# Shifted-window Swin transformer block: attention, projection, MLP and residuals

A Trainium2 kernel in raw Bass, and a series of changes to it. Each change is traced through the code, then its result is given.

The kernel takes 128 groups of 512 tokens through layer norm, shifted-window attention, projection, a second layer norm and a two-layer MLP, with loops pipelined across groups. The sync engine moves x and the output by DMA; PE does matmuls and transposes; the scalar engine does copies, Exp and Gelu; the vector engine does statistics, softmax reductions and residuals; gpsimd does rstd, softmax scaling and the low halves of the hidden tiles. The operands of the QKV and MLP matmuls are split into high and low F32R parts, whose products are accumulated in PSUM. PSUM is held as two four-bank tensors, `scores` and `ring`; in `ring` 24 named tiles take the four banks in rotation. All ordering between engines comes from counted semaphores; apart from those of the set-up and `passed`, which no engine waits for, each is waited for at a value computed from the group number.

## The inputs

The reference program's inputs, by name, type and shape:

~~~text
x: float32 [16, 64, 64, 192]
L0_conv_g1: float32 [192]
L0_conv_b1: float32 [192]
L0_conv_w_qkv: float32 [192, 576]
L0_conv_b_qkv: float32 [576]
L0_conv_rel_pos: float32 [6, 15, 15]
L0_conv_w_proj: float32 [192, 192]
L0_conv_b_proj: float32 [192]
L0_conv_g2: float32 [192]
L0_conv_b2: float32 [192]
L0_conv_w_mlp1: float32 [192, 768]
L0_conv_b_mlp1: float32 [768]
L0_conv_w_mlp2: float32 [768, 192]
L0_conv_b_mlp2: float32 [192]
~~~

## The kernel

This version passes the check below.

~~~python
from contextlib import ExitStack
import numpy as np
import concourse.bass as bass
from concourse import mybir
F32 = mybir.dt.float32
F32R = mybir.dt.float32r
ALU = mybir.AluOpType
ACT = mybir.ActivationFunctionType
AX_X = mybir.AxisListType.X
P = 128
B, H, W, C = 16, 64, 64, 192
HEADS, HD, WIN = 6, 32, 8
SHIFT = WIN // 2
WT = WIN * WIN
NWIN = W // WIN
T = WIN * W
NT = T // P
G = B * H // WIN
GPI = H // WIN
CB = C - P
HID = 4 * C
NH1 = HID // P
EPS = 1e-5
QSCALE = HD ** -0.5
MASKED = -1e30
HEAD_SETS = (slice(0, 4), slice(4, 6))
def swin_block(nc, x, wqkv, bqkv, ln, rel, mask, wproj, bproj, w1, b1, w2, b2, ident, out):
    with ExitStack() as ctx:
        def sb(name, shape, dt=F32):
            return ctx.enter_context(nc.sbuf_tensor(name, shape, dt))
        def sem(name):
            return ctx.enter_context(nc.semaphore(name))
        scores = ctx.enter_context(nc.psum_tensor("scores", [P, 4, 512], F32))
        ring = ctx.enter_context(nc.psum_tensor("ring", [P, 4, 512], F32))
        PT0, PT1, TA2, TB2 = [scores[:, i, :] for i in range(4)]
        (PV0, PV1, TA1, TB1, PJ0, PJ1, QK0, QK1, QK2, V0, V1, V2, V3, Y0, Y1, Y2, Y3,
         H0, H1, H2, H3, PT2, H4, H5) = [ring[:, i % 4, :] for i in range(24)]
        qk_bank, v_bank, y_bank = (QK0, QK1, QK2), (V0, V1, V2, V3), (Y0, Y1, Y2, Y3)
        hid_bank, pt_bank, pj_bank = (H0, H1, H2, H3, H4, H5), (PT0, PT1, PT2), (PJ0, PJ1)
        eye = sb("eye", [P, P])
        raw_qkv = sb("raw_qkv", [P, 2, 3 * C])
        raw_w1 = sb("raw_w1", [P, 2, HID])
        lncol = sb("lncol", [P, 8])
        qkv_w = sb("qkv_w", [P, 2, 2, 3 * C], F32R)
        qkv_hi, qkv_lo = qkv_w[:, :, 0, :], qkv_w[:, :, 1, :]
        w1_hi = sb("w1_hi", [P, 2, HID], F32R)
        w1_lo = sb("w1_lo", [P, 2, HID], F32R)
        raw_w2 = sb("raw_w2", [P, NH1, C])
        w2_w = sb("w2_w", [P, NH1, 2, C], F32R)
        wp = sb("wp", [P, 2, C])
        bqkv_col = sb("bqkv_col", [P, 5])
        bias_qkv = sb("bias_qkv", [P, 5])
        b1_col = sb("b1_col", [P, NH1])
        bias_hid = sb("bias_hid", [P, NH1])
        bproj_all = sb("bproj_all", [P, C])
        b2_all = sb("b2_all", [P, C])
        rel_sb = sb("rel_sb", [P, HEADS, 4 * WT])
        mask_sb = sb("mask_sb", [P, 2, 4 * WT])
        bias_att = sb("bias_att", [P, 2, HEADS, 4 * WT])
        mhalf = sb("mhalf", [P, NT])
        xin = sb("xin", [P, NT, C])
        xres = sb("xres", [P, NT, C])
        stats = sb("stats", [P, 2, NT, 6])
        mv = sb("mv", [P, 2, NT, 2])
        veps = sb("veps", [P, 2, NT])
        rstd = sb("rstd", [P, 2, NT])
        xn = sb("xn", [P, 2, NT, 2 * P])
        hA_hi = sb("hA_hi", [P, T], F32R)
        hA_lo = sb("hA_lo", [P, T], F32R)
        hB = sb("hB", [P, T], F32R)
        mA_hi = sb("mA_hi", [P, T], F32R)
        mA_lo = sb("mA_lo", [P, T], F32R)
        mB = sb("mB", [P, T], F32R)
        qT = sb("qT", [P, 2, T])
        kT = sb("kT", [P, 2, T])
        vt = sb("vt", [P, NT, C])
        prob = sb("prob", [P, HEADS, 4 * WT])
        pmax = sb("pmax", [P, HEADS * 4])
        psum_ = sb("psum_", [P, HEADS * 4])
        prec = sb("prec", [P, HEADS * 4])
        pT = sb("pT", [P, HEADS, NT, P])
        attT = sb("attT", [P, 2, T])
        x2 = sb("x2", [P, NT, C])
        x2b = sb("x2b", [P, NT, C])
        hid = sb("hid", [P, NH1, T])
        hid_hi = sb("hid_hi", [P, NH1, T], F32R)
        hid_lo = sb("hid_lo", [P, NH1, T], F32R)
        yt = sb("yt", [P, NT, C])
        consts_in = sem("consts_in")
        prep_w = sem("prep_w")
        prep_mm = sem("prep_mm")
        prep_bias = sem("prep_bias")
        prep_att = sem("prep_att")
        prep_half = sem("prep_half")
        passed = sem("passed")
        x_in = sem("x_in")
        ln_stats = [sem("ln1_stats"), sem("ln2_stats")]
        ln_mv = [sem("ln1_mv"), sem("ln2_mv")]
        ln_eps = [sem("ln1_eps"), sem("ln2_eps")]
        ln_rstd = [sem("ln1_rstd"), sem("ln2_rstd")]
        ln_norm = [sem("ln1_norm"), sem("ln2_norm")]
        ln_dup = [sem("ln1_dup"), sem("ln2_dup")]
        xres_set = sem("xres_set")
        x2b_set = sem("x2b_set")
        turned = [sem("turned1"), sem("turned2")]
        hi_set = [sem("hi1_set"), sem("hi2_set")]
        lo_set = [sem("lo1_set"), sem("lo2_set")]
        qk_mm = sem("qk_mm")
        qk_set = sem("qk_set")
        v_mm = sem("v_mm")
        v_part = sem("v_part")
        v_set = sem("v_set")
        s_mm = sem("s_mm")
        s_biased = sem("s_biased")
        s_max = sem("s_max")
        s_less = sem("s_less")
        p_exp = sem("p_exp")
        p_sum = sem("p_sum")
        p_rec = sem("p_rec")
        p_norm = sem("p_norm")
        pt_mm = sem("pt_mm")
        pt_set = [sem("pt_set0"), sem("pt_set1")]
        pt_zero = sem("pt_zero")
        pv_mm = sem("pv_mm")
        att_set = [sem("attA_set"), sem("attB_set")]
        proj_mm = sem("proj_mm")
        x2_set = sem("x2_set")
        hid_mm = sem("hid_mm")
        hid_set = sem("hid_set")
        hid_split = [sem("hid_hi_set"), sem("hid_lo_set")]
        y_mm = sem("y_mm")
        y_part = sem("y_part")
        y_set = sem("y_set")
        y_out = sem("y_out")
        half_rows = SHIFT * W
        x_halves = x.rearrange("b (r i) w c -> (b r) (i w) c", i=SHIFT)
        out_halves = out.rearrange("b (r i) w c -> (b r) (i w) c", i=SHIFT)
        tiles_of_half = half_rows // P
        def half_at(g, half):
            at = (g >> 3) * (2 * GPI) + ((2 * (g & 7) + 1 + half) & (2 * GPI - 1))
            return at if isinstance(g, int) else nc.s_assert_within(at, 0, 2 * GPI * B - 1)
        def after(eng, s, value):
            if isinstance(value, int) and value <= 0:
                return
            eng.wait_ge(s, value)
        def wait_alone(eng, s, value):
            eng.wait_ge(s, value)
            if not isinstance(value, int):
                eng.sem_inc(passed, 1)
        def ww_cols(ap):
            rows = ap.rearrange("p (i c) -> p i c", c=W)
            regular = rows[:, :, SHIFT:W - SHIFT].rearrange("p i (w j) -> p w i j", j=WIN)
            ends = rows.rearrange("p i (h j) -> p i h j", j=SHIFT)
            wrapped = ends[:, :, 0:2 * NWIN:2 * NWIN - 1, :]
            return regular, wrapped
        def win_cols(ap):
            wins = ap.rearrange("p (w i j) -> p w i j", w=NWIN, j=WIN)
            regular = wins[:, 0:NWIN - 1]
            wrapped = wins[:, NWIN - 1].rearrange("p i (h j) -> p i h j", j=SHIFT)
            return regular, wrapped
        block = ctx.enter_context(nc.Block())
        @block.sync
        def _(sp):
            def load(g):
                after(sp, ln_norm[0], g)
                after(sp, xres_set, g)
                for half in range(2):
                    sp.dma_start(
                        xin[:, half * tiles_of_half:(half + 1) * tiles_of_half, :],
                        x_halves[half_at(g, half)].rearrange("(t p) c -> p t c", p=P),
                    ).then_inc(x_in, 16)
            def store(g):
                for half in range(2):
                    at = half_at(g, half)
                    wait_alone(sp, y_set, NT * g + 2 * (half + 1))
                    sp.dma_start(
                        out_halves[at].rearrange("(t p) c -> p t c", p=P),
                        yt[:, half * tiles_of_half:(half + 1) * tiles_of_half, :],
                    ).then_inc(y_out, 16)
            load(0)
            for dst, src in (
                (lncol[:], ln), (raw_qkv[:], wqkv), (bqkv_col[:], bqkv), (eye[:], ident),
                (rel_sb[:], rel), (mask_sb[:], mask), (wp[:], wproj),
                (bproj_all[:], bproj.partition_broadcast(P)), (raw_w1[:], w1), (b1_col[:], b1),
                (raw_w2[:], w2), (b2_all[:], b2.partition_broadcast(P)),
            ):
                sp.dma_start(dst, src).then_inc(consts_in, 16)
            load(1)
            load(2)
            with sp.Fori(1, G - 2) as g:
                load(g + 2)
                store(g - 1)
            store(G - 3)
            store(G - 2)
            store(G - 1)
            sp.wait_ge(y_out, 32 * G)
        @block.tensor
        def _(pe):
            def mm(dst, lhs, rhs, first=True, last=True):
                return pe.matmul(dst, lhs, rhs, start=first, stop=last)
            def prep():
                pe.wait_ge(consts_in, 12 * 16)
                col = 0
                for m, (a, n, at) in enumerate(((0, P, 0), (P, P, 0), (2 * P, CB, 0), (2 * P + CB, CB, CB),
                                                (2 * C, P, 0), (2 * C + P, CB, 0))):
                    col = m if m < 3 else m - 1
                    dst = TA1[at:at + n, col:col + 1]
                    mm(dst, raw_qkv[:, 0, a:a + n], lncol[:, 2:3], True, False)
                    mm(dst, raw_qkv[0:CB, 1, a:a + n], lncol[0:CB, 3:4], False, True)
                for m in range(NH1):
                    dst = TB1[:, m:m + 1]
                    mm(dst, raw_w1[:, 0, m * P:(m + 1) * P], lncol[:, 6:7], True, False)
                    last = mm(dst, raw_w1[0:CB, 1, m * P:(m + 1) * P], lncol[0:CB, 7:8], False, True)
                last.then_inc(prep_mm, 1)
            def turn(g, n, bank_a, bank_b):
                pe.wait_ge(ln_dup[n], g + 1)
                for part, bank in ((0, bank_a), (1, bank_b)):
                    for t in range(NT):
                        last = pe.transpose(bank[:, t * P:(t + 1) * P],
                                            xn[:, n, t, part * P:(part + 1) * P], eye[:])
                    last.then_inc(turned[n], 1)
            def product(dst, w_hi, w_lo, m, a_hi, a_lo, b):
                cols = slice(m * P, (m + 1) * P)
                mm(dst, w_hi[:, 0, cols], a_hi, True, False)
                mm(dst, w_lo[:, 0, cols], a_hi, False, False)
                mm(dst, w_hi[:, 0, cols], a_lo, False, False)
                mm(dst, w_hi[:, 1, cols], b, False, False)
                return mm(dst, w_lo[:, 1, cols], b, False, True)
            def turn1(g):
                after(pe, hid_set, NH1 * (g - 1))
                turn(g, 0, TA1, TB1)
            def v_tile(t):
                cols, at = slice(2 * C, 3 * C), slice(t * P, (t + 1) * P)
                both = v_bank[t][:, 0:2 * C]
                mm(both, hA_hi[:, at], qkv_w[:, 0, :, cols], True, False)
                mm(both, hB[:, at], qkv_w[:, 1, :, cols], False, False)
                return mm(both[:, 0:C], hA_lo[:, at], qkv_hi[:, 0, cols], False, True)
            def score_part(heads, tt, w):
                for tp in range(2):
                    for h in heads:
                        ww = 4 * tt + 2 * tp + w
                        r = h % 4
                        rows = slice(HD * r, HD * (r + 1))
                        at = (h // 4) * 4 * WT + (2 * tt + w) * WT
                        last = mm(scores[WT * tp:WT * (tp + 1), r, at:at + WT],
                                  qT[rows, h // 4, ww * WT:(ww + 1) * WT],
                                  kT[rows, h // 4, ww * WT:(ww + 1) * WT])
                return last
            def front(g):
                pe.wait_ge(hi_set[0], 2 * g + 2)
                pe.wait_ge(lo_set[0], 2 * g + 2)
                for m in range(3):
                    if m == 2:
                        after(pe, x2_set, 2 * g - 1)
                    product(qk_bank[m], qkv_hi, qkv_lo, m, hA_hi[:], hA_lo[:], hB[:]).then_inc(qk_mm, 1)
                pe.wait_ge(qk_set, 3 * g + 2)
                after(pe, s_biased, 2 * g)
                for t in range(NT):
                    last = score_part((0, 1, 2, 3), t // 2, t % 2)
                    if t == NT - 1:
                        last.then_inc(s_mm, 1)
                        pe.wait_ge(qk_set, 3 * g + 3)
                    if t == 0:
                        after(pe, x2_set, 2 * g)
                    v_tile(t).then_inc(v_mm, 1)
            def front_end(g):
                pe.wait_ge(s_biased, 2 * g + 1)
                for t in range(NT):
                    last = score_part((4, 5), t // 2, t % 2)
                last.then_inc(s_mm, 1)
            def turn_probs(g):
                for n in range(3):
                    pe.wait_ge(p_norm, 2 * g + 1 + n // 2)
                    if n == 2:
                        after(pe, hid_set, NH1 * (g - 1) + 1)
                    for v in range(2):
                        for tt in range(2):
                            last = pe.transpose(
                                pt_bank[n][:, (2 * v + tt) * P:(2 * v + tt + 1) * P],
                                prob[:, 2 * n + v, tt * 2 * WT:(tt + 1) * 2 * WT], eye[:])
                    last.then_inc(pt_mm, 1)
            def back(g):
                for heads, n in ((range(4), 2), (range(4, HEADS), 3)):
                    pe.wait_ge(pt_set[0], 3 * g + n)
                    wait_alone(pe, pt_set[1], 3 * g + n)
                    if n == 2:
                        pe.wait_ge(v_set, NT * g + NT)
                        after(pe, hid_set, NH1 * (g - 1) + 4)
                    for t in range(NT):
                        for h in heads:
                            last = mm((PV0, PV1)[h // 4][HD * (h % 4):HD * (h % 4 + 1), t * P:(t + 1) * P],
                                      vt[:, t, h * HD:(h + 1) * HD], pT[:, h, t, :])
                    last.then_inc(pv_mm, 1)
            def project(g):
                for n in range(2):
                    for u in range(2):
                        t = slice((2 * n + u) * P, (2 * n + u + 1) * P)
                        dst = pj_bank[n][:, u * C:(u + 1) * C]
                        pe.wait_ge(att_set[0], g + 1)
                        mm(dst, attT[:, 0, t], wp[:, 0, :], True, False)
                        pe.wait_ge(att_set[1], g + 1)
                        last = mm(dst, attT[0:CB, 1, t], wp[0:CB, 1, :], False, True)
                    last.then_inc(proj_mm, 1)
            def y_tile(g, t):
                at = slice(t * P, (t + 1) * P)
                both = y_bank[t][:, 0:2 * C]
                pe.wait_ge(hid_split[0], NH1 * g + NH1)
                for m in range(NH1):
                    mm(both, hid_hi[:, m, at], w2_w[:, m, :, :], m == 0, False)
                pe.wait_ge(hid_split[1], NH1 * g + NH1)
                for m in range(NH1):
                    last = mm(both[:, 0:C], hid_lo[:, m, at], w2_w[:, m, 0, :], False, m == NH1 - 1)
                last.then_inc(y_mm, 1)
            def mlp2(g, front_ran):
                if not front_ran:
                    pe.wait_ge(x2_set, 2 * g + 4)
                for t in range(NT):
                    if t == NT - 1:
                        turn(g + 1, 1, TA2, TB2)
                    if front_ran:
                        pe.wait_ge(v_set, NT * g + 2 * NT + t + 1)
                    y_tile(g, t)
                    if front_ran and t == 0:
                        front_end(g + 2)
            def mlp1(g, woven):
                after(pe, y_set, NT * (g - 1) + 1)
                pe.wait_ge(hi_set[1], 2 * g + 1)
                cols = slice(0, P)
                mm(H0, w1_hi[:, 0, cols], mA_hi[:], True, False)
                mm(H0, w1_lo[:, 0, cols], mA_hi[:], False, False)
                pe.wait_ge(hi_set[1], 2 * g + 2)
                pe.wait_ge(lo_set[1], 2 * g + 1)
                mm(H0, w1_hi[:, 0, cols], mA_lo[:], False, False)
                pe.wait_ge(lo_set[1], 2 * g + 2)
                mm(H0, w1_hi[:, 1, cols], mB[:], False, False)
                mm(H0, w1_lo[:, 1, cols], mB[:], False, True).then_inc(hid_mm, 1)
                for m in range(1, NH1):
                    if m < NT:
                        after(pe, y_set, NT * (g - 1) + m + 1)
                    if m == 4:
                        if woven:
                            turn_probs(g + 1)
                    if m >= 4:
                        pe.wait_ge(hid_set, NH1 * g + m - 2)
                    product(hid_bank[m], w1_hi, w1_lo, m, mA_hi[:], mA_lo[:], mB[:]).then_inc(hid_mm, 1)
            prep()
            pe.wait_ge(prep_bias, 1)
            pe.wait_ge(prep_w, 1)
            turn1(0)
            front(0)
            front_end(0)
            turn_probs(0)
            back(0)
            turn1(1)
            project(0)
            front(1)
            front_end(1)
            pe.wait_ge(v_set, 2 * NT)
            turn(0, 1, TA2, TB2)
            mlp1(0, True)
            with pe.Fori(1, G - 1) as g:
                back(g)
                turn1(g + 1)
                project(g)
                front(g + 1)
                mlp2(g - 1, True)
                mlp1(g, True)
            back(G - 1)
            project(G - 1)
            mlp2(G - 2, False)
            mlp1(G - 1, False)
            for t in range(NT):
                y_tile(G - 1, t)
        @block.scalar
        def _(act):
            def copy_probs(g):
                for n in range(3):
                    act.wait_ge(pt_mm, 3 * g + 1 + n)
                    act.copy(pT[0:WT, 2 * n:2 * n + 2, :, 0:WT].rearrange("p h t q -> p (h t) q"),
                             pt_bank[n][0:WT, :].rearrange("p (x q) -> p x q", q=WT)).then_inc(pt_set[0], 1)
            def back(g):
                act.wait_ge(pv_mm, 2 * g + 2)
                for dst, src in zip(ww_cols(attT[0:CB, 1, :]), win_cols(PV1[0:CB, :])):
                    last = act.activation(dst, src, ACT.Identity, bias=bias_qkv[0:CB, 4:5])
                last.then_inc(att_set[1], 1)
            def front(g):
                for n, (bank, dst) in enumerate(((TA1, hA_hi), (TB1, hB))):
                    act.wait_ge(turned[0], 2 * g + 1 + n)
                    src_r, src_w = ww_cols(bank)
                    dst_r, dst_w = win_cols(dst[:])
                    act.copy(dst_r, src_r)
                    act.copy(dst_w, src_w).then_inc(hi_set[0], 1)
                for m in range(3):
                    act.wait_ge(qk_mm, 3 * g + 1 + m)
                    if m < 2:
                        act.activation((qT, kT)[m][:, 0, :], qk_bank[m], ACT.Identity,
                                       bias=bias_qkv[:, m:m + 1]).then_inc(qk_set, 1)
                    else:
                        act.activation(qT[0:CB, 1, :], qk_bank[m][0:CB, :], ACT.Identity,
                                       bias=bias_qkv[0:CB, m:m + 1])
                        act.activation(kT[0:CB, 1, :], qk_bank[m][CB:P, :], ACT.Identity,
                                       bias=bias_qkv[CB:P, m:m + 1]).then_inc(qk_set, 1)
                for t in range(NT):
                    act.wait_ge(v_mm, NT * g + 1 + t)
                    act.copy(vt[:, t, :], v_bank[t][:, 0:C]).then_inc(v_part, 1)
            def exps(g):
                for n, hs in enumerate(HEAD_SETS):
                    act.wait_ge(s_less, 2 * g + 1 + n)
                    act.activation(prob[:, hs], prob[:, hs], ACT.Exp).then_inc(p_exp, 1)
            def mlp1(g, woven):
                for n, (bank, dst) in enumerate(((TA2, mA_hi), (TB2, mB))):
                    act.wait_ge(turned[1], 2 * g + 1 + n)
                    act.copy(dst[:], bank).then_inc(hi_set[1], 1)
                after(act, y_mm, NT * g)
                def high(m):
                    act.wait_ge(hid_set, NH1 * g + m + 1)
                    act.copy(hid_hi[:, m, :], hid[:, m, :]).then_inc(hid_split[0], 1)
                for m in range(NH1):
                    if m == 4 and woven:
                        copy_probs(g + 1)
                    act.wait_ge(hid_mm, NH1 * g + 1 + m)
                    act.activation(hid[:, m, :], hid_bank[m], ACT.Gelu,
                                   bias=bias_hid[:, m:m + 1]).then_inc(hid_set, 1)
                    if m > 0:
                        high(m - 1)
                high(NH1 - 1)
            act.wait_ge(prep_bias, 1)
            act.wait_ge(pt_zero, 1)
            front(0)
            exps(0)
            copy_probs(0)
            back(0)
            front(1)
            exps(1)
            mlp1(0, True)
            with act.Fori(1, G - 1) as g:
                back(g)
                front(g + 1)
                exps(g + 1)
                mlp1(g, True)
            back(G - 1)
            mlp1(G - 1, False)
        @block.vector
        def _(dve):
            def prep():
                dve.memset(mhalf[:], -0.5).then_inc(prep_half, 1)
                dve.memset(pT[:].bitcast(mybir.dt.uint32), 0).then_inc(pt_zero, 1)
                dve.wait_ge(pt_zero, 1)
                dve.wait_ge(consts_in, 12 * 16)
                for n in range(2):
                    for a, b, s in ((0, P, QSCALE), (P, 2 * P, 1.0), (2 * P, 2 * P + CB, QSCALE),
                                    (2 * P + CB, 3 * C, 1.0)):
                        dve.tensor_scalar(qkv_hi[:, n, a:b], raw_qkv[:, n, a:b], lncol[:, n:n + 1], s,
                                          ALU.mult, ALU.mult)
                    dve.tensor_scalar(w1_hi[:, n, :], raw_w1[:, n, :], lncol[:, 4 + n:5 + n], None, ALU.mult)
                dve.tensor_copy(w2_w[:, :, 0, :], raw_w2[:])
                dve.wait_ge(prep_mm, 1)
                for n in range(2):
                    for a, b, s in ((0, P, QSCALE), (P, 2 * P, 1.0), (2 * P, 2 * P + CB, QSCALE),
                                    (2 * P + CB, 3 * C, 1.0)):
                        dve.tensor_scalar(raw_qkv[:, n, a:b], raw_qkv[:, n, a:b], lncol[:, n:n + 1], s,
                                          ALU.mult, ALU.mult)
                    last = dve.tensor_scalar(raw_w1[:, n, :], raw_w1[:, n, :], lncol[:, 4 + n:5 + n], None,
                                             ALU.mult)
                last.then_inc(prep_w, 1)
                dve.wait_ge(prep_w, 1)
                dve.tensor_tensor(qkv_lo[:], raw_qkv[:], qkv_hi[:], ALU.subtract)
                dve.tensor_tensor(w1_lo[:], raw_w1[:], w1_hi[:], ALU.subtract)
                dve.tensor_tensor(w2_w[:, :, 1, :], raw_w2[:], w2_w[:, :, 0, :], ALU.subtract)
                dve.tensor_tensor(bias_qkv[:, 0:4], TA1[:, 0:4], bqkv_col[:, 0:4], ALU.add)
                dve.tensor_tensor(bias_qkv[0:CB, 4:5], TA1[0:CB, 4:5], bqkv_col[0:CB, 4:5], ALU.add)
                dve.tensor_tensor(bias_hid[:], TB1[:, 0:NH1], b1_col[:], ALU.add).then_inc(prep_w, 1)
                dve.wait_ge(prep_w, 2)
                dve.tensor_scalar(bias_qkv[:, 0:1], bias_qkv[:, 0:1], QSCALE, None, ALU.mult)
                dve.tensor_scalar(bias_qkv[0:CB, 2:3], bias_qkv[0:CB, 2:3], QSCALE, None,
                                  ALU.mult).then_inc(prep_bias, 1)
                for kind in range(2):
                    for h in range(HEADS):
                        last = dve.tensor_tensor(bias_att[:, kind, h, :], rel_sb[:, h, :],
                                                 mask_sb[:, kind, :], ALU.add)
                last.then_inc(prep_att, 1)
            def moments(g, n, src):
                for t in range(NT):
                    last = dve.bn_stats(stats[:, n, t, :], src[:, t, :])
                last.then_inc(ln_stats[n], 1)
                wait_alone(dve, ln_stats[n], g + 1)
                for t in range(NT):
                    last = dve.bn_aggr(mv[:, n, t, :], stats[:, n, t, :])
                last.then_inc(ln_mv[n], 1)
            def normalise(g, n, src):
                after(dve, turned[n], 2 * g)
                dve.wait_ge(ln_rstd[n], g + 1)
                for t in range(NT):
                    last = dve.tensor_scalar(xn[:, n, t, 0:C], src[:, t, :], mv[:, n, t, 0:1],
                                             rstd[:, n, t:t + 1], ALU.subtract, ALU.mult)
                last.then_inc(ln_norm[n], 1)
                dve.wait_ge(ln_norm[n], g + 1)
                dve.tensor_copy(xn[:, n, :, C:2 * P], xn[:, n, :, P:C]).then_inc(ln_dup[n], 1)
            def moments1(g):
                dve.wait_ge(x_in, 32 * g + 32)
                moments(g, 0, xin)
            def copy_probs(g):
                for n in range(3):
                    dve.wait_ge(pt_mm, 3 * g + 1 + n)
                    dve.tensor_copy(pT[WT:P, 2 * n:2 * n + 2, :, WT:P].rearrange("p h t q -> p (h t) q"),
                                    pt_bank[n][WT:P, :].rearrange("p (x q) -> p x q", q=WT)).then_inc(pt_set[1], 1)
            def back(g):
                dve.wait_ge(pv_mm, 2 * g + 1)
                for dst, src in zip(ww_cols(attT[:, 0, :]), win_cols(PV0)):
                    last = dve.tensor_scalar(dst, src, bias_qkv[:, 3:4], None, ALU.add)
                last.then_inc(att_set[0], 1)
            def residual(g):
                after(dve, x2b_set, g)
                dve.wait_ge(xres_set, g + 1)
                for n in range(2):
                    dve.wait_ge(proj_mm, 2 * g + 1 + n)
                    dve.tensor_tensor(x2[:, 2 * n:2 * n + 2, :], xres[:, 2 * n:2 * n + 2, :],
                                      pj_bank[n][:, 0:2 * C].rearrange("p (t c) -> p t c", c=C),
                                      ALU.add).then_inc(x2_set, 1)
                dve.wait_ge(x2_set, 2 * g + 2)
                moments(g, 1, x2)
            def low1(g):
                dve.wait_ge(hi_set[0], 2 * g + 1)
                for (d, s, h) in zip(win_cols(hA_lo[:]), ww_cols(TA1), win_cols(hA_hi[:])):
                    last = dve.tensor_tensor(d, s, h, ALU.subtract)
                last.then_inc(lo_set[0], 1)
                dve.wait_ge(hi_set[0], 2 * g + 2)
                for (d, s, h) in zip(win_cols(hB[CB:P, :]), ww_cols(TB1[CB:P, :]), win_cols(hB[CB:P, :])):
                    last = dve.tensor_tensor(d, s, h, ALU.subtract)
                last.then_inc(lo_set[0], 1)
            def values(g, t):
                dve.wait_ge(v_part, NT * g + 1 + t)
                dve.tensor_tensor(vt[:, t, :], vt[:, t, :], v_bank[t][:, C:2 * C], ALU.add).then_inc(v_set, 1)
            def prob_rows(n):
                hs = HEAD_SETS[n]
                rows = slice(hs.start * 4, hs.stop * 4)
                p3 = prob[:, hs, :].rearrange("p h (w k) -> p (h w) k", k=WT)
                return rows, p3
            def biased(g, n):
                last_row = ((g & 7) + 1) >> 3
                src = (scores[:, 0:4, 0:4 * WT], scores[:, 0:2, 4 * WT:8 * WT])[n]
                dve.wait_ge(s_mm, 2 * g + 1 + n)
                dve.tensor_tensor(prob[:, HEAD_SETS[n], :], src, bias_att[:, last_row, HEAD_SETS[n], :],
                                  ALU.add).then_inc(s_biased, 1)
            def less_max(g, n):
                rows, p3 = prob_rows(n)
                dve.wait_ge(s_biased, 2 * g + 1 + n)
                dve.tensor_reduce(pmax[:, rows], p3, AX_X, ALU.max).then_inc(s_max, 1)
                dve.wait_ge(s_max, 2 * g + 1 + n)
                dve.tensor_tensor(p3, p3, pmax[:, rows].unsqueeze(2).broadcast_to([P, rows.stop - rows.start, WT]),
                                  ALU.subtract).then_inc(s_less, 1)
            def sums(g, n):
                rows, p3 = prob_rows(n)
                dve.wait_ge(p_exp, 2 * g + 1 + n)
                dve.tensor_reduce(psum_[:, rows], p3, AX_X, ALU.add).then_inc(p_sum, 1)
                dve.wait_ge(p_sum, 2 * g + 1 + n)
                dve.reciprocal(prec[:, rows], psum_[:, rows]).then_inc(p_rec, 1)
            def mlp_lo(g):
                dve.wait_ge(hi_set[1], 2 * g + 1)
                dve.tensor_tensor(mA_lo[:], TA2, mA_hi[:], ALU.subtract).then_inc(lo_set[1], 1)
                dve.wait_ge(hi_set[1], 2 * g + 2)
                dve.tensor_tensor(mB[CB:P, :], TB2[CB:P, :], mB[CB:P, :], ALU.subtract).then_inc(lo_set[1], 1)
            def result(g, t):
                if t == 0:
                    dve.wait_ge(x2b_set, g + 1)
                    after(dve, y_out, 32 * g)
                dve.wait_ge(y_mm, NT * g + 1 + t)
                dve.tensor_tensor(yt[:, t, :], x2b[:, t, :], y_bank[t][:, 0:C], ALU.add).then_inc(y_part, 1)
                dve.wait_ge(y_part, NT * g + 1 + t)
                dve.tensor_tensor(yt[:, t, :], yt[:, t, :], y_bank[t][:, C:2 * C], ALU.add).then_inc(y_set, 1)
            def steps(g, first=False, last=False, x_after=True):
                back(g)
                if not last:
                    low1(g + 1)
                residual(g)
                if last:
                    normalise(g, 1, x2)
                else:
                    values(g + 1, 0)
                    normalise(g, 1, x2)
                    values(g + 1, 1)
                    biased(g + 1, 0)
                    values(g + 1, 2)
                    values(g + 1, 3)
                    less_max(g + 1, 0)
                    biased(g + 1, 1)
                    less_max(g + 1, 1)
                if not first:
                    result(g - 1, 0)
                mlp_lo(g)
                if not first:
                    result(g - 1, 1)
                if not last:
                    sums(g + 1, 0)
                if not first:
                    result(g - 1, 2)
                if not last:
                    sums(g + 1, 1)
                if not first:
                    result(g - 1, 3)
                if x_after and not last:
                    moments1(g + 2)
                if not last:
                    copy_probs(g + 1)
                if x_after and not last:
                    normalise(g + 2, 0, xin)
            prep()
            moments1(0)
            normalise(0, 0, xin)
            low1(0)
            for t in range(NT):
                values(0, t)
            dve.wait_ge(prep_att, 1)
            for n in range(2):
                biased(0, n)
                less_max(0, n)
            moments1(1)
            sums(0, 0)
            sums(0, 1)
            normalise(1, 0, xin)
            copy_probs(0)
            steps(0, first=True)
            with dve.Fori(1, G - 2) as g:
                steps(g)
            steps(G - 2, x_after=False)
            steps(G - 1, last=True)
            for t in range(NT):
                result(G - 1, t)
        @block.gpsimd
        def _(pool):
            def scale(g, n):
                wait_alone(pool, ln_mv[n], g + 1)
                pool.tensor_scalar(veps[:, n, :], mv[:, n, :, 1], EPS, None, ALU.add).then_inc(ln_eps[n], 1)
                pool.wait_ge(ln_eps[n], g + 1)
                pool.tensor_tensor(rstd[:, n, :], veps[:, n, :], mhalf[:], ALU.pow).then_inc(ln_rstd[n], 1)
            def keep_x(g):
                pool.wait_ge(x_in, 32 * g + 32)
                after(pool, x2_set, 2 * g)
                pool.tensor_tensor(xres[:], xin[:], bproj_all[:].unsqueeze(1).broadcast_to([P, NT, C]),
                                   ALU.add).then_inc(xres_set, 1)
            def keep_x2(g):
                after(pool, y_set, NT * g)
                pool.tensor_tensor(x2b[:], x2[:], b2_all[:].unsqueeze(1).broadcast_to([P, NT, C]),
                                   ALU.add).then_inc(x2b_set, 1)
            def probs(g):
                for n, hs in enumerate(HEAD_SETS):
                    rows = slice(hs.start * 4, hs.stop * 4)
                    p3 = prob[:, hs, :].rearrange("p h (w k) -> p (h w) k", k=WT)
                    pool.wait_ge(p_rec, 2 * g + 1 + n)
                    pool.tensor_tensor(p3, p3, prec[:, rows].unsqueeze(2).broadcast_to([P, rows.stop - rows.start, WT]),
                                       ALU.mult).then_inc(p_norm, 1)
            def low(g):
                for m in range(NH1):
                    pool.wait_ge(hid_split[0], NH1 * g + m + 1)
                    pool.tensor_tensor(hid_lo[:, m, :], hid[:, m, :], hid_hi[:, m, :],
                                       ALU.subtract).then_inc(hid_split[1], 1)
            pool.wait_ge(prep_half, 1)
            scale(0, 0)
            pool.wait_ge(consts_in, 12 * 16)
            keep_x(0)
            scale(1, 0)
            probs(0)
            with pool.Fori(0, G - 2) as g:
                scale(g, 1)
                keep_x(g + 1)
                probs(g + 1)
                scale(g + 2, 0)
                keep_x2(g)
                low(g)
            scale(G - 2, 1)
            keep_x(G - 1)
            probs(G - 1)
            keep_x2(G - 2)
            low(G - 2)
            scale(G - 1, 1)
            keep_x2(G - 1)
            low(G - 1)
def _token(win_kind):
    i, j = np.meshgrid(np.arange(WIN), np.arange(WIN), indexing="ij")
    if win_kind == "wrapped":
        j = (j + SHIFT) % WIN
    return i.ravel(), j.ravel()
def _places():
    iq = np.zeros((P, 4 * WT), np.int64)
    jq, ik, jk, wrap = iq.copy(), iq.copy(), iq.copy(), np.zeros((P, 4 * WT), bool)
    for tp in range(2):
        for tt in range(2):
            for w in range(2):
                last = 4 * tt + 2 * tp + w == NWIN - 1
                i, j = _token("wrapped" if last else "regular")
                rows, cols = slice(WT * tp, WT * (tp + 1)), slice((2 * tt + w) * WT, (2 * tt + w + 1) * WT)
                iq[rows, cols], jq[rows, cols] = i[:, None], j[:, None]
                ik[rows, cols], jk[rows, cols] = i[None, :], j[None, :]
                wrap[rows, cols] = last
    return iq, jq, ik, jk, wrap
def _lay_out(inputs):
    a = {k: np.asarray(v) for k, v in inputs.items()}
    f = np.float32
    p = "L0_conv_"
    def two_parts(w):
        return np.ascontiguousarray(np.stack([w[:P], np.concatenate([w[P:], w[P:]])], 1))
    def two_cols(v):
        return np.stack([v[:P], np.concatenate([v[P:], v[P:]])], 1)
    order = np.concatenate([np.arange(0, P), np.arange(C, C + P), np.arange(P, C), np.arange(C + P, 2 * C),
                            np.arange(2 * C, 3 * C)])
    bq = a[p + "b_qkv"][order]
    zeros = np.zeros(CB, f)
    bqkv = np.stack([bq[0:P], bq[P:2 * P], bq[2 * P:3 * P], bq[2 * C:2 * C + P],
                     np.concatenate([bq[2 * C + P:], zeros])], 1)
    ln = np.concatenate([two_cols(a[p + n]) for n in ("g1", "b1", "g2", "b2")], 1)
    iq, jq, ik, jk, wrap = _places()
    rel = a[p + "rel_pos"][:, iq - ik + WIN - 1, jq - jk + WIN - 1].transpose(1, 0, 2)
    across_cols = wrap & ((jq < SHIFT) != (jk < SHIFT))
    across_rows = (iq < SHIFT) != (ik < SHIFT)
    mask = np.stack([across_cols, across_cols | across_rows], 1).astype(f) * f(MASKED)
    c = np.ascontiguousarray
    return {
        "x": c(a["x"]), "wqkv": two_parts(a[p + "w_qkv"][:, order]), "bqkv": c(bqkv), "ln": c(ln),
        "rel": c(rel), "mask": c(mask), "wproj": two_parts(a[p + "w_proj"]), "bproj": c(a[p + "b_proj"]),
        "w1": two_parts(a[p + "w_mlp1"]), "b1": c(a[p + "b_mlp1"].reshape(NH1, P).T),
        "w2": c(a[p + "w_mlp2"].reshape(NH1, P, C).transpose(1, 0, 2)), "b2": c(a[p + "b_mlp2"]),
        "ident": np.eye(P, dtype=f),
    }
def kernel(**inputs):
    import concourse.bacc as bacc
    from concourse.bass_utils import run_bass_kernel_spmd
    arrays = _lay_out(inputs)
    nc = bacc.Bacc("TRN2", target_bir_lowering=False, num_devices=1)
    args = {k: nc.dram_tensor(f"in_{k}", v.shape, F32, kind="ExternalInput").ap() for k, v in arrays.items()}
    out = nc.dram_tensor("out", (B, H, W, C), F32, kind="ExternalOutput").ap()
    swin_block(nc, out=out, **args)
    r = run_bass_kernel_spmd(nc, [{f"in_{k}": v for k, v in arrays.items()}], core_ids=[0])
    return r.results[0]["out"]
~~~

## The check

Each version is built for the chip and then run in the instruction-level simulator with its race detector on. The run must end, and the outputs must be finite and agree with the reference within bounds. A version can fail by a data race (a PSUM bank conflict among them), a semaphore race, a deadlock, NaN or inf, wrong values, a read of memory that it has not written, or a refusal by the build. The simulator fills memory that was never written with NaN and refuses most reads of bytes that still belong to an earlier tile.

## Change 1, to the kernel above

~~~diff
--- before.py
+++ after.py
@@ -301,29 +301,34 @@
                         pe.wait_ge(att_set[1], g + 1)
                         last = mm(dst, attT[0:CB, 1, t], wp[0:CB, 1, :], False, True)
                     last.then_inc(proj_mm, 1)
-            def y_tile(g, t):
+            def y_tile(g, t, scores_of=None):
                 at = slice(t * P, (t + 1) * P)
                 both = y_bank[t][:, 0:2 * C]
                 pe.wait_ge(hid_split[0], NH1 * g + NH1)
                 for m in range(NH1):
                     mm(both, hid_hi[:, m, at], w2_w[:, m, :, :], m == 0, False)
+                if scores_of is not None:
+                    front_end(scores_of)
                 pe.wait_ge(hid_split[1], NH1 * g + NH1)
                 for m in range(NH1):
                     last = mm(both[:, 0:C], hid_lo[:, m, at], w2_w[:, m, 0, :], False, m == NH1 - 1)
                 last.then_inc(y_mm, 1)
             def mlp2(g, front_ran):
-                if not front_ran:
+                if front_ran:
+                    for t in range(NT - 1):
+                        pe.wait_ge(v_set, NT * g + 2 * NT + t + 1)
+                        y_tile(g, t, g + 2 if t == 0 else None)
+                    pe.wait_ge(v_set, NT * g + 3 * NT)
+                else:
                     pe.wait_ge(x2_set, 2 * g + 4)
-                for t in range(NT):
-                    if t == NT - 1:
-                        turn(g + 1, 1, TA2, TB2)
-                    if front_ran:
-                        pe.wait_ge(v_set, NT * g + 2 * NT + t + 1)
-                    y_tile(g, t)
-                    if front_ran and t == 0:
-                        front_end(g + 2)
+                    for t in range(NT - 1):
+                        y_tile(g, t)
+                pe.wait_ge(y_set, NT * g + 1)
+                turn(g + 1, 1, TA2, TB2)
+                pe.wait_ge(y_set, NT * g + 2)
+                y_tile(g, NT - 1)
             def mlp1(g, woven):
-                after(pe, y_set, NT * (g - 1) + 1)
+                after(pe, y_set, NT * g - 1)
                 pe.wait_ge(hi_set[1], 2 * g + 1)
                 cols = slice(0, P)
                 mm(H0, w1_hi[:, 0, cols], mA_hi[:], True, False)
~~~

The change moves front_end inside tile 0's y_tile, adds y_set waits before the TA2/TB2 transposes and the last y_tile, and raises mlp1's first y_set threshold. Two things are to be checked: whether every new y_set value is reached by result calls that steps can run without the waiting PE work, and whether Y0's accumulation stays intact across the score matmuls issued between its two halves.

During `mlp2(g, ...)` the vector engine is in `steps(g + 1)`: `result(g, 0)`, `mlp_lo(g + 1)`, `result(g, 1)`, `sums(g + 2, 0)`, `result(g, 2)`. The wait for 4g + 1 needs `result(g, 0)`, whose tile PE has issued. The wait for 4g + 2 also needs `mlp_lo(g + 1)`, which needs `hi_set[1]`; the `turn(g + 1, 1, TA2, TB2)` that feeds it stands ahead of that wait. The next `mlp1` asks for 4g + 3, so `result(g, 2)`: tile 2 is issued, and the `sums(g + 2, 0)` ahead of it needs exponentials of scores that `front(g + 2)` issued before tile 0. `mlp1(0)` passes -1, which `after` skips.

Y0 is index 13, ring bank 1. `front_end` handles heads 4 and 5, which write banks 0 and 1 of `scores`. The Trainium skill's PSUM page limits a starting matmul's clearing to the bank it writes, so Y0's bits stay set and the `hid_lo` half adds. `front_end(g + 2)` waits for `biased(g + 2, 0)`, which precedes `result(g, 0)` and needs no `y_mm` of tile 0.

Verdict: it passes the check.

Result: the version passed the check.

## Change 2, on top of change 1

~~~diff
--- before.py
+++ after.py
@@ -270,9 +270,8 @@
                 last.then_inc(s_mm, 1)
             def turn_probs(g):
                 for n in range(3):
+                    after(pe, hid_set, NH1 * (g - 1) + 1 + n)
                     pe.wait_ge(p_norm, 2 * g + 1 + n // 2)
-                    if n == 2:
-                        after(pe, hid_set, NH1 * (g - 1) + 1)
                     for v in range(2):
                         for tt in range(2):
                             last = pe.transpose(
@@ -285,12 +284,11 @@
                     wait_alone(pe, pt_set[1], 3 * g + n)
                     if n == 2:
                         pe.wait_ge(v_set, NT * g + NT)
-                        after(pe, hid_set, NH1 * (g - 1) + 4)
                     for t in range(NT):
                         for h in heads:
                             last = mm((PV0, PV1)[h // 4][HD * (h % 4):HD * (h % 4 + 1), t * P:(t + 1) * P],
                                       vt[:, t, h * HD:(h + 1) * HD], pT[:, h, t, :])
-                    last.then_inc(pv_mm, 1)
+                last.then_inc(pv_mm, 1)
             def project(g):
                 for n in range(2):
                     for u in range(2):
@@ -340,13 +338,15 @@
                 mm(H0, w1_hi[:, 1, cols], mB[:], False, False)
                 mm(H0, w1_lo[:, 1, cols], mB[:], False, True).then_inc(hid_mm, 1)
                 for m in range(1, NH1):
-                    if m < NT:
-                        after(pe, y_set, NT * (g - 1) + m + 1)
+                    if m == 3:
+                        after(pe, y_set, NT * g)
                     if m == 4:
                         if woven:
                             turn_probs(g + 1)
-                    if m >= 4:
-                        pe.wait_ge(hid_set, NH1 * g + m - 2)
+                        pe.wait_ge(hid_set, NH1 * g + 4)
+                    if m == 5 and woven:
+                        pe.wait_ge(pt_set[0], 3 * g + 4)
+                        wait_alone(pe, pt_set[1], 3 * g + 4)
                     product(hid_bank[m], w1_hi, w1_lo, m, mA_hi[:], mA_lo[:], mB[:]).then_inc(hid_mm, 1)
             prep()
             pe.wait_ge(prep_bias, 1)
@@ -375,6 +375,8 @@
             mlp2(G - 2, False)
             mlp1(G - 1, False)
             for t in range(NT):
+                if t == NT - 1:
+                    pe.wait_ge(y_set, NT * (G - 1) + 2)
                 y_tile(G - 1, t)
         @block.scalar
         def _(act):
@@ -384,7 +386,7 @@
                     act.copy(pT[0:WT, 2 * n:2 * n + 2, :, 0:WT].rearrange("p h t q -> p (h t) q"),
                              pt_bank[n][0:WT, :].rearrange("p (x q) -> p x q", q=WT)).then_inc(pt_set[0], 1)
             def back(g):
-                act.wait_ge(pv_mm, 2 * g + 2)
+                act.wait_ge(pv_mm, g + 1)
                 for dst, src in zip(ww_cols(attT[0:CB, 1, :]), win_cols(PV1[0:CB, :])):
                     last = act.activation(dst, src, ACT.Identity, bias=bias_qkv[0:CB, 4:5])
                 last.then_inc(att_set[1], 1)
@@ -510,7 +512,7 @@
                     dve.tensor_copy(pT[WT:P, 2 * n:2 * n + 2, :, WT:P].rearrange("p h t q -> p (h t) q"),
                                     pt_bank[n][WT:P, :].rearrange("p (x q) -> p x q", q=WT)).then_inc(pt_set[1], 1)
             def back(g):
-                dve.wait_ge(pv_mm, 2 * g + 1)
+                dve.wait_ge(pv_mm, g + 1)
                 for dst, src in zip(ww_cols(attT[:, 0, :]), win_cols(PV0)):
                     last = dve.tensor_scalar(dst, src, bias_qkv[:, 3:4], None, ALU.add)
                 last.then_inc(att_set[0], 1)
@@ -592,17 +594,16 @@
                     less_max(g + 1, 1)
                 if not first:
                     result(g - 1, 0)
-                mlp_lo(g)
-                if not first:
                     result(g - 1, 1)
                 if not last:
                     sums(g + 1, 0)
                 if not first:
                     result(g - 1, 2)
+                mlp_lo(g)
+                if not first:
+                    result(g - 1, 3)
                 if not last:
                     sums(g + 1, 1)
-                if not first:
-                    result(g - 1, 3)
                 if x_after and not last:
                     moments1(g + 2)
                 if not last:
~~~

The change increments pv_mm once per group with matching waits, regroups PE's hid_set, y_set and pt_set waits, and moves mlp_lo and sums(g + 1, 1) later in steps. Two things are to be checked: whether H3 and PT2 have been read before back overwrites their banks with PV0 and PV1, and whether the new steps order satisfies every PE wait in mlp2 and mlp1 without a cycle.

H3 and PV0 are indices 20 and 0, both ring bank 0; PT2 and PV1 are 21 and 1, both bank 1. In `mlp1(g)` PE waits for `hid_set` at `NH1 * g + 4` before product 4, so the fourth Gelu has read H3 before `back(g + 1)` is issued. The second pass of `back` waits for both `pt_set` counts at 3g + 3, the third copies, before it writes PV1. The one `pv_mm` increment sits on the last PV1 matmul; the Trainium skill's TensorE page has matmuls complete in program order, so g + 1 covers PV0 and PV1.

`steps(g)` gives results 0 and 1 of group g - 1, `sums(g + 1, 0)`, result 2, `mlp_lo(g)`, result 3, `sums(g + 1, 1)`. The `y_set` waits for 4g - 3, 4g - 2 and 4g - 1 use results 0 to 2, whose tiles are issued first. `mlp_lo(g)` needs only the scalar engine's copies of transposes already issued. Result 3 needs tile 3, also issued, and gives the 4g awaited before product 3. `sums(g + 1, 1)` feeds `turn_probs` before product 4, and `copy_probs` then meets product 5's wait. No circle forms.

Verdict: it passes the check.

Result: the version passed the check.

## Change 3, on top of change 2

~~~diff
--- before.py
+++ after.py
@@ -32,9 +32,8 @@
             return ctx.enter_context(nc.semaphore(name))
         scores = ctx.enter_context(nc.psum_tensor("scores", [P, 4, 512], F32))
         ring = ctx.enter_context(nc.psum_tensor("ring", [P, 4, 512], F32))
-        PT0, PT1, TA2, TB2 = [scores[:, i, :] for i in range(4)]
-        (PV0, PV1, TA1, TB1, PJ0, PJ1, QK0, QK1, QK2, V0, V1, V2, V3, Y0, Y1, Y2, Y3,
-         H0, H1, H2, H3, PT2, H4, H5) = [ring[:, i % 4, :] for i in range(24)]
+        (PV0, PV1, TA1, TB1, PJ0, PJ1, QK0, QK1, QK2, V0, V1, V2, V3, Y0, Y1, Y2, TA2, TB2, Y3,
+         H0, H1, H2, H3, PT0, PT1, PT2, H4, H5) = [ring[:, i % 4, :] for i in range(28)]
         qk_bank, v_bank, y_bank = (QK0, QK1, QK2), (V0, V1, V2, V3), (Y0, Y1, Y2, Y3)
         hid_bank, pt_bank, pj_bank = (H0, H1, H2, H3, H4, H5), (PT0, PT1, PT2), (PJ0, PJ1)
         eye = sb("eye", [P, P])
~~~

The change moves PT0, PT1, TA2 and TB2 from scores into ring, which becomes a 28-entry rotation and shifts the banks of Y3 and H0 to H3. Two things are to be checked: whether V3, Y0 and Y1 are fully read before TA2, TB2 and Y3 overwrite their banks, and whether existing waits order PT0, PT1 and PT2 against H0, H1, H2, H5, PV0 and PV1.

In the 28-entry list V3 and TA2 are indices 12 and 16 (bank 0), Y0 and TB2 13 and 17 (bank 1), Y1 and Y3 14 and 18 (bank 2). In `mlp2(g, ...)` PE waits for `v_set` at `NT * g + 3 * NT`, every V tile of group g + 2, and for `y_set` at 4g + 1, the read of Y0, before `turn`. The wait for 4g + 2, the read of Y1, precedes tile 3. The closing tile loop has its own wait at `NT * (G - 1) + 2`.

H0 and H3 follow Y2 and Y3, read by `y_set` at 4g - 1 and 4g. H1 and H2 follow TA2 and TB2, read by `hi_set[1]` and `lo_set[1]` at 2g + 2. PT0, PT1 and PT2 reuse the banks of H0, H1 and H2; `turn_probs(g + 1)` waits for `hid_set` at 6g + 1, 6g + 2 and 6g + 3 before each. H5 follows PT0 behind both `pt_set` counts at 3g + 4. `back(g + 1)` waits for 3g + 5 before PV0, which follows PT1, and 3g + 6 before PV1, which follows PT2. Each of these reuses has its wait. In the prologue `turn_probs(0)` finds the V tiles read, since `p_norm` depends on `sums(0, 0)`, which follows every `values(0, t)` on the vector queue.

Verdict: it passes the check.

Result: the version passed the check.

## Change 4, on top of change 2

~~~diff
--- before.py
+++ after.py
@@ -269,8 +269,8 @@
                     last = score_part((4, 5), t // 2, t % 2)
                 last.then_inc(s_mm, 1)
             def turn_probs(g):
+                after(pe, hid_set, NH1 * (g - 1) + 3)
                 for n in range(3):
-                    after(pe, hid_set, NH1 * (g - 1) + 1 + n)
                     pe.wait_ge(p_norm, 2 * g + 1 + n // 2)
                     for v in range(2):
                         for tt in range(2):
@@ -299,14 +299,12 @@
                         pe.wait_ge(att_set[1], g + 1)
                         last = mm(dst, attT[0:CB, 1, t], wp[0:CB, 1, :], False, True)
                     last.then_inc(proj_mm, 1)
-            def y_tile(g, t, scores_of=None):
+            def y_tile(g, t):
                 at = slice(t * P, (t + 1) * P)
                 both = y_bank[t][:, 0:2 * C]
                 pe.wait_ge(hid_split[0], NH1 * g + NH1)
                 for m in range(NH1):
                     mm(both, hid_hi[:, m, at], w2_w[:, m, :, :], m == 0, False)
-                if scores_of is not None:
-                    front_end(scores_of)
                 pe.wait_ge(hid_split[1], NH1 * g + NH1)
                 for m in range(NH1):
                     last = mm(both[:, 0:C], hid_lo[:, m, at], w2_w[:, m, 0, :], False, m == NH1 - 1)
@@ -315,7 +313,9 @@
                 if front_ran:
                     for t in range(NT - 1):
                         pe.wait_ge(v_set, NT * g + 2 * NT + t + 1)
-                        y_tile(g, t, g + 2 if t == 0 else None)
+                        y_tile(g, t)
+                        if t == 0:
+                            front_end(g + 2)
                     pe.wait_ge(v_set, NT * g + 3 * NT)
                 else:
                     pe.wait_ge(x2_set, 2 * g + 4)
@@ -407,9 +407,6 @@
                                        bias=bias_qkv[0:CB, m:m + 1])
                         act.activation(kT[0:CB, 1, :], qk_bank[m][CB:P, :], ACT.Identity,
                                        bias=bias_qkv[CB:P, m:m + 1]).then_inc(qk_set, 1)
-                for t in range(NT):
-                    act.wait_ge(v_mm, NT * g + 1 + t)
-                    act.copy(vt[:, t, :], v_bank[t][:, 0:C]).then_inc(v_part, 1)
             def exps(g):
                 for n, hs in enumerate(HEAD_SETS):
                     act.wait_ge(s_less, 2 * g + 1 + n)
@@ -428,9 +425,10 @@
                     act.wait_ge(hid_mm, NH1 * g + 1 + m)
                     act.activation(hid[:, m, :], hid_bank[m], ACT.Gelu,
                                    bias=bias_hid[:, m:m + 1]).then_inc(hid_set, 1)
-                    if m > 0:
-                        high(m - 1)
-                high(NH1 - 1)
+                    if m < 4:
+                        high(m)
+                high(4)
+                high(5)
             act.wait_ge(prep_bias, 1)
             act.wait_ge(pt_zero, 1)
             front(0)
@@ -536,6 +534,8 @@
                     last = dve.tensor_tensor(d, s, h, ALU.subtract)
                 last.then_inc(lo_set[0], 1)
             def values(g, t):
+                dve.wait_ge(v_mm, NT * g + 1 + t)
+                dve.tensor_copy(vt[:, t, :], v_bank[t][:, 0:C]).then_inc(v_part, 1)
                 dve.wait_ge(v_part, NT * g + 1 + t)
                 dve.tensor_tensor(vt[:, t, :], vt[:, t, :], v_bank[t][:, C:2 * C], ALU.add).then_inc(v_set, 1)
             def prob_rows(n):
@@ -556,12 +556,13 @@
                 dve.wait_ge(s_max, 2 * g + 1 + n)
                 dve.tensor_tensor(p3, p3, pmax[:, rows].unsqueeze(2).broadcast_to([P, rows.stop - rows.start, WT]),
                                   ALU.subtract).then_inc(s_less, 1)
-            def sums(g, n):
-                rows, p3 = prob_rows(n)
-                dve.wait_ge(p_exp, 2 * g + 1 + n)
-                dve.tensor_reduce(psum_[:, rows], p3, AX_X, ALU.add).then_inc(p_sum, 1)
-                dve.wait_ge(p_sum, 2 * g + 1 + n)
-                dve.reciprocal(prec[:, rows], psum_[:, rows]).then_inc(p_rec, 1)
+            def sums(g):
+                for n in range(2):
+                    rows, p3 = prob_rows(n)
+                    dve.wait_ge(p_exp, 2 * g + 1 + n)
+                    dve.tensor_reduce(psum_[:, rows], p3, AX_X, ALU.add).then_inc(p_sum, 1)
+                    dve.wait_ge(p_sum, 2 * g + 1 + n)
+                    dve.reciprocal(prec[:, rows], psum_[:, rows]).then_inc(p_rec, 1)
             def mlp_lo(g):
                 dve.wait_ge(hi_set[1], 2 * g + 1)
                 dve.tensor_tensor(mA_lo[:], TA2, mA_hi[:], ALU.subtract).then_inc(lo_set[1], 1)
@@ -596,20 +597,18 @@
                     result(g - 1, 0)
                     result(g - 1, 1)
                 if not last:
-                    sums(g + 1, 0)
+                    sums(g + 1)
+                if x_after and not last:
+                    moments1(g + 2)
                 if not first:
                     result(g - 1, 2)
                 mlp_lo(g)
                 if not first:
                     result(g - 1, 3)
-                if not last:
-                    sums(g + 1, 1)
                 if x_after and not last:
-                    moments1(g + 2)
+                    normalise(g + 2, 0, xin)
                 if not last:
                     copy_probs(g + 1)
-                if x_after and not last:
-                    normalise(g + 2, 0, xin)
             prep()
             moments1(0)
             normalise(0, 0, xin)
@@ -621,8 +620,7 @@
                 biased(0, n)
                 less_max(0, n)
             moments1(1)
-            sums(0, 0)
-            sums(0, 1)
+            sums(0)
             normalise(1, 0, xin)
             copy_probs(0)
             steps(0, first=True)
~~~

The change moves the vt copy to the vector engine, returns front_end to after y_tile, merges turn_probs' hid_set waits, and reorders high, sums, moments1 and normalise. Two things are to be checked: whether values writes vt only after back's matmuls have read the previous group's contents, and whether the new order in steps lets the y_set, x_in, p_exp and ln_rstd waits all complete without a cycle.

PE's `back(g)` matmuls read `vt`, and the last of them raises `pv_mm` to g + 1. `steps(g)` opens with the vector `back(g)`, which waits for g + 1; `values(g + 1, t)` follows on the same in-order queue. Each tile of group g has therefore been read before it is overwritten. The scalar copies are deleted, so `v_part` gains one per tile, from the very copy that the add must follow.

`steps(g)` then runs results 0 and 1 of group g - 1, `sums(g + 1)`, `moments1(g + 2)`, result 2, `mlp_lo(g)`, result 3, `normalise(g + 2, 0, xin)`, `copy_probs(g + 1)`. `p_exp` needs only the two `less_max` calls already made. `x_in` needs `load(g + 2)`, freed by `normalise(g + 1, 0, xin)` in `steps(g - 1)` and by `keep_x(g + 1)`, which needs `residual(g)`; on the sync queue it stands ahead of `store(g - 1)`, so it does not wait for results 2 and 3. Results 0 to 2 give PE 4g - 3 to 4g - 1 ahead of `mlp_lo(g)`; result 3, its tile issued, gives 4g before product 3. `ln_rstd[0]` comes from `scale(g + 2, 0)`, behind `probs(g + 1)`, which needs only `sums(g + 1)`. `copy_probs` then meets product 5's wait, so no cycle exists.

Verdict: it passes the check.

Result: the version passed the check.

## Change 5, to the kernel above

~~~diff
--- before.py
+++ after.py
@@ -290,7 +290,7 @@
                         for h in heads:
                             last = mm((PV0, PV1)[h // 4][HD * (h % 4):HD * (h % 4 + 1), t * P:(t + 1) * P],
                                       vt[:, t, h * HD:(h + 1) * HD], pT[:, h, t, :])
-                    last.then_inc(pv_mm, 1)
+                last.then_inc(pv_mm, 1)
             def project(g):
                 for n in range(2):
                     for u in range(2):
~~~

The change moves the pv_mm increment in the tensor engine's back out of the heads loop, so it is attached only to the last matmul of each group. Two things are to be checked: whether that one increment is raised only after all PV0 and PV1 matmuls of the group are complete, and whether pv_mm reaches the values 2 * g + 1 and 2 * g + 2 that the two consumers' back functions await.

PE's `back` now runs both head sets and then executes `last.then_inc(pv_mm, 1)` once; `last` is head 5's matmul at t = 3, the final write to PV1. Matmuls on PE complete in program order, so that increment follows every PV0 and PV1 write of the group. Nothing is read too early through it.

The count is now one per group, so after `back(0)` it is 1. The vector `back(0)` waits for 2 * 0 + 1 = 1 and raises `att_set[0]`. The scalar `back(0)` waits for 2 * 0 + 2 = 2. PE's next increment is in `back(1)`, at the top of its loop, behind `turn1(1)` and `project(0)`. `project(0)` stops at `pe.wait_ge(att_set[1], g + 1)`, a value of 1 that only the scalar `back(0)` can supply. So the scalar engine waits for PE's `back(1)`, and PE, still ahead of it, waits for the scalar `back(0)`. The vector engine joins them in `low1(1)`, waiting for `hi_set[0]` at 3 from the scalar `front(1)`, which is queued behind the blocked wait. The kernel deadlocks in group 0.

Verdict: it deadlocks.

Result: the version deadlocked.

~~~text
DeadlockException: Deadlock detected!
simulate(): machine quiescent with 49 timeline(s) still parked — deadlock:
  core 0 I-1099: parked on SemWait { wait: SyncWait { sync_type: semaphore, id: 145, ant_name: Some("pv_mm"), wait_mode: sem_ge_imm, wait_value: Some(2), wait_reg: None }, receive_overhead_ns: 8 }
  core 0 I-1100: parked on DeviceAcquire { device: Engine { engine: Activation, component: WAIT_STAGE }, role: OTHER, parts: DeviceParts { mask: 65535, mode: 0 } }
  core 0 I-1102: parked on DeviceAcquire { device: Engine { engine: Activation, component: WAIT_STAGE }, role: OTHER, parts: DeviceParts { mask: 65535, mode: 0 } }
  core 0 I-1103: parked on DeviceAcquire { device: Engine { engine: Activation, component: WAIT_STAGE }, role: OTHER, parts: DeviceParts { mask: 65535, mode: 0 } }
[cut]
~~~
